# A change to a kernel

A Trainium2 kernel in Tile. Each change is traced through the code before it is run; then its result is given, and at the end why.

## The kernel

This version passes the check below. Parts that the changes do not touch are left out, as marked.

~~~python
from contextlib import ExitStack
from collections import deque
from heapq import heapify, heapreplace
from math import exp
from random import Random
import numpy as np
import concourse.bass as bass
import concourse.tile as tile
from concourse import mybir
F32 = mybir.dt.float32
F32R = mybir.dt.float32r
BF16 = mybir.dt.bfloat16
AF = mybir.ActivationFunctionType
ALU = mybir.AluOpType
AX = mybir.AxisListType
PSUM = bass.MemoryType.PSUM
DRAM = bass.MemoryType.DRAM
P = 128
D = 256
H = 16
C = 16
E = 8
HID = 128
QC = 512
TQ = QC // P
VW = 4 * (C + 1) + 15
EPS = 1e-5
SCALE = 1.0 / 16.0
BIG = 3e38
LEAD0 = 3
LEAD = 6
HORIZON = 46
COMMIT = 10
LATE = 0.01, 0.1, 16
TURNS = 60
NET = 6
BANKS = 7
class Plan:
    class Engine:
        def __init__(self, real, book):
            self.real, self.book = real, book
        def __getattr__(self, name):
            f = getattr(self.real, name)
            def call(*a, **k):
                r = f(*a, **k)
                aps = [x for x in list(a) + list(k.values()) if hasattr(x, "tensor")]
                self.book(name, aps[0], aps[1:], k)
                return r
            return call
    def __init__(self):
        self.clock = dict.fromkeys(("PE", "DVE", "ACT", "POOL", "SP"), 0.0)
        self.ready, self.read, self.before = {}, {}, {}
        self.rings = {}
        self.mode, self.drained, self.group, self.fresh = None, 0.0, [0.0, 0.0], [True, True]
    def wrap(self, key, real):
        return Plan.Engine(real, getattr(self, "book_" + key.lower()))
    def level(self):
        t = max(self.clock.values())
        self.clock = dict.fromkeys(self.clock, t)
        self.group = [t, t]
        for d in self.ready, self.read:
            for k in d:
                d[k] = min(d[k], t)
    def when(self, *tiles):
        return max([self.ready.get(x.tensor.name, 0.0) for x in tiles], default=0.0)
    def opened(self, ring, n, t):
        r = self.rings.setdefault(ring, [])
        if len(r) >= n:
            self.before[t.tensor.name] = r[-n]
        r.append(t.tensor.name)
        return t
    def free(self, ring, n):
        r = self.rings.get(ring, [])
        return self.read.get(r[-n], float("inf")) if len(r) >= n else 0.0
    def waits(self, out, ins, lat):
        w = max([self.ready.get(x.tensor.name, 0.0) + lat for x in ins], default=0.0)
        before = self.before.pop(out.tensor.name, None)
        return w if before is None else max(w, self.read.get(before, 0.0) + 55)
    def run(self, key, out, ins, ns, w, end):
        name = out.tensor.name
        t = max(self.clock[key], w)
        self.clock[key] = t + ns
        for x in ins:
            self.read[x.tensor.name] = max(self.read.get(x.tensor.name, 0.0), t + ns + end)
        self.ready[name] = max(self.ready.get(name, 0.0), t + ns + end)
        return t
# ... lines 87 to 119 left out
    def book_dve(self, name, out, ins, k):
        self.run("DVE", out, ins, 66 + 1.04 * max(x.free_size() for x in [out] + ins), self.waits(out, ins, 40), 85)
    def book_act(self, name, out, ins, k):
        self.run("ACT", out, ins, 20 + 0.875 * out.free_size() + 130 * (len(ins) - 1), self.waits(out, ins, 105), 105)
    def book_pool(self, name, out, ins, k):
        self.run("POOL", out, ins, 180 + 2.1 * out.free_size() + (800 if k or out.free_size() < 8 else 0), self.waits(out, ins, 60), 60)
    def book_sp(self, name, out, ins, k):
        self.run("SP", out, ins, 60, self.waits(out, ins, 100), 2300 + out.size() / 40)
class Ahead:
    def __init__(self):
        self.random = Random(1).random
    def run(self, seq, i, state):
        (pe, g0, g1, drained, f0, f1, mode, dve, act, ban, exps, free, nm, ns, na, no, vfree, ip, idd, late) = state
# ... lines 133 to 268 left out
        def again():
            nonlocal state
            k = 0
            while k < len(later):
                if self.run(later[k:k + 1], 0, state) is not None:
                    state = self.end
                    out.append(later.pop(k))
                    k = 0
                else:
                    k += 1
# ... lines 279 to 292 left out
        def mark(i):
            del marks[i + 1:]
            for k in range(i * step, n - step, step):
                self.run(seq[k:k + step], 0, marks[-1])
                marks.append(self.end)
# ... lines 298 to 300 left out
        for _ in range(turns):
# ... lines 302 to 325 left out
    cols, at, parts = {}, 0, []
    def put(name, a):
        nonlocal at
        a = np.broadcast_to(np.asarray(a, np.float32), (P, np.shape(a)[-1]))
        cols[name] = (at, at + a.shape[1])
        parts.append(a)
        at += a.shape[1]
# ... lines 333 to 347 left out
def pad_array(L):
    pad = np.zeros((32, L), np.float32)
    pad[15] = 1.0
    return pad
def body(tc, B, L, cols, x, wqkv, bqk, wst, bst, bv, wo, bo, wg, w1, w2, w3, sw1, sw2, sw3, ebias, cst, pad, out):
    nc = tc.nc
    plan = Plan()
    V, S, G, T = (plan.wrap(*x) for x in (("DVE", nc.vector), ("ACT", nc.scalar), ("POOL", nc.gpsimd), ("PE", nc.tensor)))
    Q = plan.wrap("SP", nc.sync)
    nchunk = B * L // QC
    NT = B * L // P
    NK = L // P
    NKC = L // QC
    NPER = L // QC
    MXS = 2 * 4 * 2 * NKC // NK
    ctx = ExitStack()
    pool = lambda name, bufs=1, space=None: ctx.enter_context(
        tc.tile_pool(name=name, bufs=bufs, **({"space": space} if space else {})))
    cp = pool("const")
    sb = pool("sb")
    ps_av = pool("ps_av", 1, PSUM)
    first_m = tc.tile_pool(name="first_m", bufs=3, space=PSUM)
    ps_m, ps_b = first_m.__enter__(), None
    dr = pool("dr", 1, DRAM)
    r2 = lambda a: a.rearrange("p a b -> p (a b)")
    def need(kind, ns=0, *tiles, more=0, act=940):
        return kind, ns, tiles, more, act
    def gate(open_):
        return "g", open_, (), 0, 0
    def mtile(name):
        if ps_b is None:
            return plan.opened("m", 3, ps_m.tile([P, 512], F32, tag="m", name=name))
        k = min(range(BANKS), key=lambda k: (plan.free(f"b{k}", 1), k))
        return plan.opened(f"b{k}", 1, ps_b.tile([P, 512], F32, tag=f"b{k}", name=name))
    stile = mtile
    def rows(t, c):
        return t[c * QC:(c + 1) * QC, :].rearrange("(t p) d -> p t d", p=P)
    f4s, f4_dead = [], {""}
    def f4(name, dt=F32):
        f4s.append(name)
        return sb.tile([P, 2, QC], dt, tag="f4", name=name, bufs=3)
    def f4_free(n):
        return all(x in f4_dead for x in ([""] * 3 + f4s)[-3:][:n])
    def hl(name, tag="hp", bufs=2):
        return [sb.tile([P, 2, QC], F32R, tag=tag, name=f"{name}{q}", bufs=bufs) for q in "hl"]
    xin = {}
    def load_x(ch, **kw):
        xin[ch] = sb.tile([P, TQ, D], F32, name=f"x_{ch}", **(kw or dict(tag="x", bufs=2)))
        Q.dma_start(xin[ch], rows(x, ch))
    load_x(0)
    cs = cp.tile([P, cst.shape[1]], F32, tag="cs", name="cs")
    K = {n: cs[:, a:b] for n, (a, b) in cols.items()}
    ident = K["ident"]
    def load_w(src, tag, bufs):
        tmp = sb.tile([P, 2, src.shape[1]], F32, tag=tag, name="wt", bufs=bufs)
        Q.dma_start(tmp, src.rearrange("(t p) n -> p t n", p=P))
        return tmp
    def split(name, tmp, out=None, eng=None):
        h, l = out or [cp.tile([P, 2, tmp.shape[2]], F32R, tag=f"{name}{q}", name=f"{name}{q}") for q in "hl"]
        S.copy(h, tmp)
        (eng or V).tensor_tensor(l, tmp, h.bitcast(F32), ALU.subtract)
        return h, l
    def small(name, src, shape):
        t = cp.tile(shape, F32, tag=name, name=name)
        Q.dma_start(t, src)
        return t
# ... lines 414 to 423 left out
    wob = sb.tile([P, 2, QC], F32, tag="et", name="wob", bufs=6)
# ... lines 425 to 427 left out
    def mm3(o, lhs, rhs, lsl, rsl):
        k = 0
        for t in range(2):
            for a, b in ((0, 0), (0, 1), (1, 0)):
                T.matmul(o, lhs[a][:, t, lsl], rhs[b][:, t, rsl], start=k == 0, stop=k == 5)
                k += 1
    def mm3g(o, lhs, rhs, lsl, rsl):
        k = 0
        for t in range(2):
            for a, b in ((0, 0), (0, 1), (1, 0)):
                T.matmul(o, lhs[a][:, t, lsl], rhs[b][:, t, rsl], start=k == 0, stop=k == 5)
                k += 1
            if t == 0:
                yield need("c2", 705)
    kst = [cp.tile([P, 2, L], F32R, tag=f"kst{i}", name=f"kst{i}") for i in range(2)]
    qst = [cp.tile([P, 2, QC], F32R, tag=f"qst{i}", name=f"qst{i}") for i in range(3)]
    kd = [dr.tile([H, 64, L], F32, tag=f"kd{i}", name=f"kd{i}") for i in range(B)]
    qd = [dr.tile([H, 64, L], F32, tag=f"qd{i}", name=f"qd{i}") for i in range(B)]
    vd = [dr.tile([P, 4, NK, VW], F32, tag=f"vd{i}", name=f"vd{i}") for i in range(B)]
    ad = [dr.tile([H, 32, L], F32, tag=f"ad{i}", name=f"ad{i}") for i in range(B)]
    resd = dr.tile([B * L, D], F32, tag="resd", name="resd")
    nhalf = cp.tile([P, TQ], F32, tag="nhalf", name="nhalf")
    V.memset(nhalf, -0.5)
    def fill_rows(t, r0, h0, h1, tok=slice(0, L)):
        src = pad[r0:r0 + 16, tok]
        Q.dma_start(t[h0:h1, 48:64, tok], src.unsqueeze(0).broadcast_to([h1 - h0, 16, src.shape[1]]))
    def layernorm(X, Y, name):
        st = sb.tile([P, TQ, 6], F32, tag="bnst", name=f"st_{name}", bufs=2)
        mv = sb.tile([P, TQ, 2], F32, tag="bnmv", name=f"mv_{name}", bufs=2)
        rs = sb.tile([P, 2, TQ], F32, tag="bnrs", name=f"rs_{name}", bufs=2)
# ... lines 458 to 470 left out
    def to_channels(src, name, keep=None, fast=False, out=None):
        h, l = out or hl(f"t_{name}")
        if not fast:
            for c in range(2):
                f = keep[:, c, :] if keep is not None else sb.tile([P, QC], F32, tag="qkf", name=f"f_{name}{c}", bufs=2)
                pt = stile(f"pt_{name}{c}")
                for i in range(TQ):
                    T.transpose(pt[:, i * P:(i + 1) * P], src[:, i, c * P:(c + 1) * P], ident)
                S.copy(f, pt)
                G.tensor_copy(h[:, c, :], f)
                G.tensor_tensor(l[:, c, :], f, h[:, c, :].bitcast(F32), ALU.subtract)
                if c == 0:
                    yield need("s1", 436, act=470)
            return h, l
        for c in range(2):
            pt = mtile(f"pt_{name}{c}")
            for i in range(TQ):
                T.transpose(pt[:, i * P:(i + 1) * P], src[:, i, c * P:(c + 1) * P], ident)
            S.copy(keep[:, c, :], pt)
            S.copy(h[:, c, :], pt)
            V.tensor_tensor(l[:, c, :], pt, h[:, c, :].bitcast(F32), ALU.subtract)
            yield
        return h, l
    mark = {}
    xTs = {}
    vts = [cp.tile([P, 4, 2, VW], F32, tag=f"vt{i}", name=f"vt{i}") for i in range(2)]
    for t in vts:
        G.memset(t, 1.0)
    def qk_proj(b, c, m, alloc=None):
# ... lines 500 to 511 left out
        hi = sb.tile([P, QC], F32R, tag="hi", name=f"hi_{n}", bufs=3)
        lo = sb.tile([P, QC], F32R, tag="lo", name=f"lo_{n}", bufs=3)
        f = sb.tile([P, QC], F32, tag="qkf", name=f"qkf_{n}", bufs=2)
        S.activation(f, pp, AF.Identity, bias=b_qk[:, m:m + 1])
        (S.copy if alloc else G.tensor_copy)(hi, f)
        mark["G"] = G.tensor_tensor(lo, f, hi.bitcast(F32), ALU.subtract).ins
# ... lines 518 to 521 left out
    def v_proj(b, c, half, alloc=None):
# ... lines 523 to 526 left out
        for j in range(2):
            i = 2 * half + j
            mm3(pv[:, j * D:(j + 1) * D], xT, w_v, slice(i * P, (i + 1) * P), slice(0, D))
            if not alloc and j == 0:
                yield need("c2", 705)
        if alloc:
            yield
        for j in range(2):
            S.copy(vt[:, :, j, 0:68].rearrange("p g (h c) -> p g h c", c=17)[:, :, :, 0:16],
                   pv[:, j * D:(j + 1) * D].rearrange("p (g h c) -> p g h c", g=4, c=16))
        k0 = c * TQ + 2 * half
        Q.dma_start(vd[b][:, :, k0:k0 + 2, :], vt)
    xls = {}
    def norm(b, c):
        n = f"{b}_{c}"
        xls[b, c] = sb.tile([P, TQ, D], F32, tag="xn" if b == 0 and c % 2 else "xl", name=f"xl_{n}", bufs=1)
        yield from layernorm(xin[b * NPER + c], xls[b, c], f"a{n}")
    def residual(b, c):
        ch = b * NPER + c
        X, xl = xin.pop(ch), xls[b, c]
        for i in range(TQ):
            G.tensor_tensor(X[:, i, :], X[:, i, :], xl[:, i, :], ALU.add)
            if i % 2:
                yield need("p", 1400)
        for i in range(TQ):
            G.tensor_tensor(X[:, i, :], X[:, i, :], b_o, ALU.add)
            if i % 2:
                yield need("p", 1400 if i == 1 else 0)
        Q.dma_start(rows(resd, ch), X)
    normed, turned_x, stored = set(), set((0, c) for c in range(NPER)), set((0, c) for c in range(NPER))
    def prev(b, c, n=1):
        k = b * NPER + c - n
        return k // NPER, k % NPER
    def qkv_first(b, c):
        yield gate(lambda: prev(b, c, 2) in stored)
        load_x(b * NPER + c)
        tok = slice(c * QC, (c + 1) * QC)
        fill_rows(kd[b], 0, 0, H, tok)
        fill_rows(qd[b], 16, 0, H, tok)
        yield gate(lambda: prev(b, c) in stored and prev(b, c) in turned_x)
        yield need("d", 420, xin[b * NPER + c], more=3)
        yield from norm(b, c)
        normed.add((b, c))
        sums.append(store(b, c))
    def store(b, c):
        yield need("p", 1400, xls[b, c])
        yield from residual(b, c)
        stored.add((b, c))
    def qkv(b, c):
        yield gate(lambda: (b, c) in normed)
        yield need("s1", 436, xls[b, c], more=1, act=470)
        xTs[b, c] = yield from to_channels(xls[b, c], f"x{b}_{c}", out=hl(f"t_x{b}_{c}", "hq"))
        turned_x.add((b, c))
        for k, m in enumerate((2, 3, 0, 1)):
            yield need("s2", 705, *xTs[b, c], more=5 - k, act=470 if k < 4 else 660)
            yield from qk_proj(b, c, m)
        for half in range(2):
            yield need("s2", 705, *xTs[b, c], more=1 - half, act=530)
            yield from v_proj(b, c, half)
        del xTs[b, c]
    oh = cp.tile([P, NT, 2, E], BF16, tag="oh", name="oh")
    wgt = cp.tile([P, NT, 2], F32, tag="wgt", name="wgt")
    RN = {b * NPER + c: f"{b}_{c}" for b in range(B) for c in range(NPER)}
    def route(ch, x2T):
        n = f"{ch}"
        r = lambda nm, shape, dt=F32: sb.tile(shape, dt, tag="r_" + nm, name=f"{nm}_{n}", bufs=1)
        yield need("m1", 300, x2T)
# ... lines 594 to 652 left out
    ah = cp.tile([P, 2, HID], F32R, tag="ah", name="ah")
    al = cp.tile([P, 2, HID], F32R, tag="al", name="al")
    abT = cp.tile([P, E, 8], F32, tag="abT", name="abT")
    acc8 = cp.tile([8, D], F32, tag="acc8", name="acc8")
    x8 = cp.tile([P, 2, 8], F32, tag="x8", name="x8")
    def tables():
        with tc.issue_after(mark["G"]):
            G.memset(ah.bitcast(F32), 0.0)
            G.memset(al.bitcast(F32), 0.0)
        aT = sb.tile([P, 2, E, 8], F32, tag="aT8", name="aT8", bufs=1)
        bT = sb.tile([P, E, 8], F32, tag="bT8", name="bT8", bufs=1)
        wes = {}
        def load(e):
            wes[e] = sb.tile([P, 2, 2, HID], F32, tag="x", name=f"we_{e}", bufs=2)
            for q in range(2):
                Q.dma_start(wes[e][:, q], (w1, w3)[q][e].rearrange("(t p) n -> p t n", p=P))
        load(0)
        for e in range(E):
            if e + 1 < E:
                load(e + 1)
            yield need("s1", 450, wes[e])
            pa = stile(f"ta{e}")
            for q in range(2):
                for t in range(2):
                    T.matmul(pa[:, 8 * q:8 * q + 8], wes[e][:, q, t, :], x8[:, t, :], start=t == 0, stop=t == 1)
            S.copy(aT[:, 0, e, :], pa[:, 0:8])
            S.copy(bT[:, e, :], pa[:, 8:16])
        yield need("p", 300, aT, bT)
        G.tensor_copy(aT[:, 1], aT[:, 0])
        G.tensor_tensor(abT, bT, aT[:, 0], ALU.mult)
        yield need("s1", 109, aT)
        pt = stile("tb")
        T.transpose(pt[:, 0:P], aT.rearrange("p d e j -> p (d e j)"), ident)
        for d in range(2):
            r0 = 64 * d
            S.copy(ah[r0:r0 + 64, d, :], pt[r0:r0 + 64, 0:P])
            V.tensor_tensor(al[r0:r0 + 64, d, :], pt[r0:r0 + 64, 0:P], ah[r0:r0 + 64, d, :].bitcast(F32), ALU.subtract)
        yield need("p")
    NR = 2 * NT
    NR0 = NR - 2 * TQ
    of = oh.rearrange("p t s e -> p (t s) e")
    wf = wgt.rearrange("p t s -> p (t s)")
    M = {}
    def moe_first():
        yield gate(lambda: not side)
        cs_ = sb.tile([P, 2, E], F32, tag="m_cs", name="m_cs", bufs=1)
        wsq = sb.tile([P, NR], F32, tag="m_wsq", name="m_wsq", bufs=1)
        oj = sb.tile([P, NR, E], F32, tag="xl", name="m_oj", bufs=1)
        M.update(cs=cs_, wsq=wsq, oj=oj)
        yield need("d", 2000)
        moe_rows(0, NR0, 0)
        yield need("p")
    def moe_rows(r0, r1, k):
        cs_, wsq, oj = M["cs"], M["wsq"], M["oj"]
        V.tensor_reduce(cs_[:, k, :], of[:, r0:r1, :].rearrange("p r e -> p e r"), AX.X, ALU.add)
        G.tensor_tensor(wsq[:, r0:r1], wf[:, r0:r1], wf[:, r0:r1], ALU.mult)
        G.tensor_tensor(oj[:, r0:r1, :], of[:, r0:r1, :], wsq[:, r0:r1].unsqueeze(2).broadcast_to([P, r1 - r0, E]), ALU.mult)
    def moe():
        moe_rows(NR0, NR, 1)
        cs_, oj = M["cs"], M["oj"]
        pc = mtile("m_pc")
        for k in range(2):
            T.matmul(pc[0:E, 0:P], cs_[:, k, :], K["ones"], start=k == 0, stop=k == 1)
        tot = sb.tile([E, P], F32, tag="mr", name="m_tot", bufs=2)
        V.tensor_copy(tot, pc[0:E, 0:P])
        cum = mtile("m_cum")
        T.matmul(cum[:, 0:E + 1], tot, K["below"][0:E, :], start=True, stop=True)
        ge = sb.tile([P, NR, E + 1], BF16, tag="vst", name="m_ge", bufs=2)
        oe = sb.tile([P, NR, E], BF16, tag="hq", name="m_oe", bufs=2)
        gb = sb.tile([P, E, 32], F32, tag="qkf", name="m_gb", bufs=2)
        G.memset(gb, 0.0)
        w_2 = []
        pg = ps_av.tile([P, QC], F32, tag="av", name="pg")
        GR = 8
        NG = NR // GR
        ows, oTs, ths = {}, {}, {}
        def ranges(r0, r1):
            n = r1 - r0
            V.tensor_tensor(ge[:, r0:r1], K["rows"][:, r0:r1].unsqueeze(2).broadcast_to([P, n, E + 1]),
                            cum[:, 0:E + 1].unsqueeze(1).broadcast_to([P, n, E + 1]), ALU.is_ge)
            V.tensor_tensor(oe[:, r0:r1], ge[:, r0:r1, 0:E], ge[:, r0:r1, 1:E + 1], ALU.subtract)
        def pick(g):
            sl = slice(g * GR, (g + 1) * GR)
            ob = sb.tile([P, GR, E, 8], BF16, tag="x", name=f"ob_{g}", bufs=2)
            ow = ows[g] = sb.tile([P, GR, E, 8], F32, tag="lo", name=f"ow_{g}", bufs=3)
            ee = oe[:, sl, :].unsqueeze(3).broadcast_to([P, GR, E, 8])
            V.tensor_tensor(ob, ee, of[:, sl, :].unsqueeze(2).broadcast_to([P, GR, E, 8]), ALU.mult)
            G.tensor_tensor(ow, ee, oj[:, sl, :].unsqueeze(2).broadcast_to([P, GR, E, 8]), ALU.mult)
            pt = mtile(f"mo_{g}")
            obf = ob.rearrange("p r e j -> p (r e j)")
            for q in range(GR // 2):
                T.matmul(pt[:, q * P:(q + 1) * P], obf[:, q * P:(q + 1) * P], identb, start=True, stop=True)
            oT = oTs[g] = sb.tile([P, GR // 2, P], F32R, tag="hi", name=f"oT_{g}", bufs=3)
            V.tensor_copy(r2(oT), pt)
        def hidden(g):
# ... lines 748 to 752 left out
            th = ths[g] = sb.tile([P, GR, HID], F32, tag="et", name=f"mth_{g}", bufs=6)
            r0 = g * GR
            for q in range(4):
                S.activation(th[:, q, :], pu[0][:, q * HID:(q + 1) * HID], AF.Sigmoid, scale=wf[:, r0 + q:r0 + q + 1])
            V.tensor_tensor(th[:, 4:8, :], pu[1].rearrange("p (q h) -> p q h", q=4),
                            wf[:, r0 + 4:r0 + 8].unsqueeze(2).broadcast_to([P, 4, HID]), ALU.mult)
            S.activation(r2(th[:, 4:8, :]), r2(th[:, 4:8, :]), AF.Sigmoid)
        def gather(g):
            th, ow = ths.pop(g), ows.pop(g)
            for q in range(GR):
                k = 64 * (q % 2)
                T.matmul(pg[k:k + 64, 0:HID], ow[:, q].rearrange("p e j -> p (e j)"), th[:, q, :],
                         start=g == 0 and q < 2, stop=g == NG - 1 and q >= GR - 2, tile_position=(0, k))
        STEP = 4
        for g in range(NG + 2):
            if g % STEP == 0 and g < NG:
                ranges(g * GR, min(NR, (g + STEP) * GR))
            if g < NG:
                pick(g)
            if 1 <= g <= NG:
                hidden(g - 1)
            if g >= 2:
                gather(g - 2)
            if g == NG // 2:
                for h in range(2):
                    w_2.append(f4(f"w2_{h}").rearrange("p t (e n) -> p (t e) n", n=D))
                    Q.dma_start(w_2[h], w2[4 * h:4 * h + 4].rearrange("e p n -> p e n"))
            yield
        sg = sb.tile([P, HID], F32, tag="mr", name="m_sg", bufs=2)
        V.tensor_copy(sg, pg[:, 0:HID])
        ph = mtile("m_ph")
        T.matmul(ph[:, 0:64], sg, K["pair"], start=True, stop=True)
        V.tensor_tensor(gb[:, :, 0:8], ph[:, 0:64].rearrange("p (e j) -> p e j", e=E), abT, ALU.mult)
        pr = mtile("m_pr")
        for e in range(E):
            k = 32 * (e % 4)
            T.matmul(pr[k:k + 32, 0:D], gb[:, e, :], w_2[e // 4][:, e % 4, :], start=e < 4, stop=e >= 4, tile_position=(0, k))
        s4 = sb.tile([P, D], F32, tag="qkf", name="m_s4", bufs=2)
# ... lines 791 to 797 left out
    def post_first(b, c, nh=H):
# ... lines 799 to 802 left out
        s1 = sb.tile([P, w], F32, tag="s1", name=f"s1_{n}", bufs=1)[0:nh * QC // w, :]
# ... lines 804 to 810 left out
        rd = dr.tile([H * QC], F32, tag="rd", name=f"rd_{n}", bufs=2)
# ... lines 812 to 820 left out
    def halves(b, c, ahl):
        yield gate(lambda: (b, c) in scaled)
        aT, parts = scaled.pop((b, c))
        yield need("p", 5200, aT)
        for t, np_ in parts:
            G.tensor_copy(ahl[0][0:np_, t, :], aT[0:np_, t, :])
            G.tensor_tensor(ahl[1][0:np_, t, :], aT[0:np_, t, :], ahl[0][0:np_, t, :].bitcast(F32), ALU.subtract)
        f4_dead.add(f"aT_{b}_{c}")
    def post_a(b, c, ahl=None, space=None):
        ch = b * NPER + c
        n = f"{b}_{c}"
        fast = ahl is not None
        R = sb.tile([P, TQ, D], F32, tag="r", name=f"res_{n}", bufs=1)
        Q.dma_start(R, rows(resd, ch))
        if not fast:
            ahl = hl(f"at_{n}")
            yield from halves(b, c, ahl)
            yield need("m2", 705, *ahl, R, more=1)
        x1 = sb.tile([P, TQ, D], F32, tag="x1", name=f"x1_{n}", bufs=2)
        for half in range(2):
            po = mtile(f"po_{n}_{half}")
            for j in range(2):
                i = 2 * half + j
                mm3(po[:, j * D:(j + 1) * D], ahl, W["w_o"], slice(i * P, (i + 1) * P), slice(0, D))
                if j == 0 and not fast:
                    yield need("c2", 705)
            V.tensor_tensor(r2(x1[:, 2 * half:2 * half + 2, :]), po, r2(R[:, 2 * half:2 * half + 2, :]), ALU.add)
            yield need("d", 420, x1) if half else need("m2", 705)
        x2 = sb.tile([P, TQ, D], F32, tag="xn", name=f"x2_{n}", bufs=1)
        yield from layernorm(x1, x2, f"b{n}")
        yield gate(lambda: f4_free(1))
        yield need("s1", 436, x2, more=1, act=470)
        x2T = f4(f"x2T_{n}")
        x2hl = yield from to_channels(x2, f"x2{n}", keep=x2T, fast=fast, out=space)
        return ch, n, x1, x2T, x2hl
    last = {}
    def post_last():
        last["ahl"] = hl("at_last")
        yield from halves(B - 1, NPER - 1, last["ahl"])
    def last_heads(ao):
        pt = mtile("lh0")
        for i in range(TQ):
            T.transpose(pt[:, i * P:(i + 1) * P], ao[:, i * P:(i + 1) * P], ident)
        p4 = pt.rearrange("p (t h w) -> p t h w", t=TQ, w=32)
        rc = sb.tile([P, TQ, 4], F32, tag="rc", name="rc", bufs=1)
        at = sb.tile([P, TQ, P], F32, tag="qkf", name="lh_at", bufs=2)
        G.memset(at, 0.0)
        V.reciprocal(rc, p4[:, :, :, 16])
        V.tensor_tensor(at[:, :, 64:].rearrange("p t (h c) -> p t h c", c=16), p4[:, :, :, 0:16],
                        rc.unsqueeze(3).broadcast_to([P, TQ, 4, 16]), ALU.mult)
        pt = mtile("lh1")
        for i in range(TQ):
            T.transpose(pt[:, i * P:(i + 1) * P], at[:, i, :], ident)
        h, l = last["ahl"]
        S.copy(h[64:, 1, :], pt[64:, :])
        V.tensor_tensor(l[64:, 1, :], pt[64:, :], h[64:, 1, :].bitcast(F32), ALU.subtract)
    def write(ch, x1):
        if ch == 0:
            S.copy(acc8, x1[0:8, 0, :])
            Q.dma_start(out[8:P, :], x1[8:P, 0, :])
            Q.dma_start(out[P:QC, :].rearrange("(t p) d -> p t d", p=P), x1[:, 1:, :])
        else:
            Q.dma_start(rows(out, ch), x1)
    def shared(ch, n, x1, x2T, x2hl):
        yield gate(lambda: f4_free(1))
        yield need("s2", 705, *x2hl, more=3)
        hT = f4(f"hT_{n}")
        ths = []
        for m in range(2):
            pa = stile(f"pa_{n}_{m}")
            yield from mm3g(pa, W["s_1"], x2hl, slice(m * P, (m + 1) * P), slice(0, QC))
            th = sb.tile([P, QC], F32, tag="sth", name=f"th_{n}_{m}", bufs=2)
            sg = sb.tile([P, QC], F32, tag="lo", name=f"sg_{n}_{m}", bufs=3)
            S.activation(th, pa, AF.Tanh, scale=0.5)
            S.copy(sg, pa)
            G.tensor_tensor(th, th, K["ones"][:, 0:1].broadcast_to([P, QC]), ALU.add)
            G.tensor_tensor(th, th, sg, ALU.mult)
            ths.append(th)
            yield need("s2", 705, more=2 - 2 * m)
            pb = stile(f"pb_{n}_{m}")
            yield from mm3g(pb, W["s_3"], x2hl, slice(m * P, (m + 1) * P), slice(0, QC))
            S.mul(hT[:, m, :], pb, 0.5)
            G.tensor_tensor(hT[:, m, :], hT[:, m, :], th, ALU.mult)
            if m == 0:
                yield need("s2", 705, more=1)
        yield need("p", 4600, hT)
        hhl = hl(f"hT_{n}")
        G.tensor_copy(r2(hhl[0]), r2(hT))
        G.tensor_tensor(r2(hhl[1]), r2(hT), r2(hhl[0]).bitcast(F32), ALU.subtract)
        f4_dead.add(f"hT_{n}")
        for half in range(2):
            yield need("m2", 705, *hhl, more=1 - half)
            pd = mtile(f"pd_{n}_{half}")
            for j in range(2):
                i = 2 * half + j
                mm3(pd[:, j * D:(j + 1) * D], hhl, W["s_2"], slice(i * P, (i + 1) * P), slice(0, D))
                if j == 0:
                    yield need("c2", 705)
            xv = r2(x1[:, 2 * half:2 * half + 2, :])
            V.tensor_tensor(xv, pd, xv, ALU.add)
        write(ch, x1)
    def post_b(ch, n, x1, x2T, x2hl, rt, eng=G, hhl=None):
        hT = f4(f"hT_{n}")
        hhl = hhl or hl(f"hT_{n}")
        for m in range(2):
            pa = mtile(f"pa_{n}_{m}")
            mm3(pa, W["s_1"], x2hl, slice(m * P, (m + 1) * P), slice(0, QC))
            th = sb.tile([P, QC], F32, tag="sth", name=f"th_{n}_{m}", bufs=2)
            S.activation(th, pa, AF.Tanh, scale=0.5)
            if eng is G:
                yield
            if eng is None:
                S.copy(hT[:, m, :], pa)
                G.tensor_tensor(th, th, K["ones"][:, 0:1].broadcast_to([P, QC]), ALU.add)
                G.tensor_tensor(th, th, hT[:, m, :], ALU.mult)
            else:
                V.scalar_tensor_tensor(th, th, 1.0, pa, ALU.add, ALU.mult)
            yield
            next(rt, None)
            yield
            pb = mtile(f"pb_{n}_{m}")
            mm3(pb, W["s_3"], x2hl, slice(m * P, (m + 1) * P), slice(0, QC))
            if eng is None:
                S.mul(hT[:, m, :], pb, 0.5)
                G.tensor_tensor(hT[:, m, :], hT[:, m, :], th, ALU.mult)
            else:
                V.scalar_tensor_tensor(hT[:, m, :], pb, 0.5, th, ALU.mult, ALU.mult)
            S.copy(hhl[0][:, m, :], hT[:, m, :])
            (eng or G).tensor_tensor(hhl[1][:, m, :], hT[:, m, :], hhl[0][:, m, :].bitcast(F32), ALU.subtract)
            yield
            next(rt, None)
            yield
        yield
        for half in range(2):
            pd = mtile(f"pd_{n}_{half}")
            for j in range(2):
                i = 2 * half + j
                mm3(pd[:, j * D:(j + 1) * D], hhl, W["s_2"], slice(i * P, (i + 1) * P), slice(0, D))
            xv = r2(x1[:, 2 * half:2 * half + 2, :])
            V.tensor_tensor(xv, pd, xv, ALU.add)
            yield
        write(ch, x1)
    def spare(i):
        t = kst[1 - kslot[kset[-1]]][:, i // 2, (i % 2) * 2 * QC:(i % 2 + 1) * 2 * QC]
        return t.rearrange("p (t n) -> p t n", t=2)
    def post(b, c):
        p = yield from post_a(b, c)
        ch, x2T = p[0], p[3]
        if ch == 0:
            G.tensor_copy(x8, x2T[:, :, 0:8])
            if B == 1:
                queue.append(tables())
        side.append(route(ch, x2T))
        yield from shared(*p)
    def finish():
        def front():
            p = last["q"] = yield from post_a(B - 1, NPER - 1, last["ahl"], (spare(0), spare(1)))
            yield from route(p[0], p[3])
            yield from moe()
        def behind():
            while "q" not in last:
                yield
            yield from post_b(*last["q"], iter(()), None)
        live = [front(), behind()]
        while live:
            for g in list(live):
                try:
                    next(g)
                except StopIteration:
                    live.remove(g)
    queue, posts, side, norms, sums, firsts = (deque() for _ in range(6))
    done = {}
    posted = []
    todo = [8, 0]
    first_need = need("p")
    wants = {}
    units = [(b, g, c) for b in range(B - 1) for g in range(4) for c in range(NPER)]
    units += [(B - 1, g, c) for g in (3, 2, 1, 0) for c in range(NPER - 1)] + [(B - 1, g, NPER - 1) for g in range(4)]
    fresh = [u == 0 or units[u][:2] != units[u - 1][:2] for u in range(len(units))]
    kset = np.cumsum(fresh) - 1
    kslot = [int(k % 2) for k in range(kset[-1] + 1)]
# ... lines 1002 to 1004 left out
    def kq(u, p):
        s = kslot[kset[u]]
        if s == 2:
            return lambda r0, r1, k0, k1: spare_k[k0 // QC][r0:r1, p, k0 % QC:k0 % QC + k1 - k0], qst[u % 3][:, p, :]
        return lambda r0, r1, k0, k1: kst[s][r0:r1, p, k0:k1], qst[u % 3][:, p, :]
    def load_unit(u):
        b, g, c = units[u]
        if fresh[u] and u != len(units) - 3:
            src = kd[b][4 * g:4 * g + 4].rearrange("(p h) r n -> (h r) p n", p=2)
            if kslot[kset[u]] == 2:
                spare_k.extend(hl("k_hq", "hq"))
                spare_k.extend(sb.tile([P, 2, QC], F32R, tag="x", name=f"k_x{i}", bufs=2) for i in range(2))
                for i in range(4):
# ... lines 1018 to 1022 left out
    def load_v(u):
        b, g, c = units[u]
        if fresh[u]:
            vst[kset[u]] = sb.tile([P, NK, VW], F32, tag="vst", name=f"vst_{kset[u]}", bufs=2)
            mark["D"] = Q.dma_start(vst[kset[u]], vd[b][:, g]).ins
    turned = set()
    mms = [cp.tile([P, 32], F32R, tag=f"mm{i}", name=f"mm{i}") for i in range(2)]
# ... lines 1030 to 1032 left out
    def mx_stream():
        for u in range(len(units)):
            ms = sb.tile([P, 4, TQ, NKC], F32, tag="ms", name=f"ms_{u}", bufs=2)
# ... lines 1036 to 1052 left out
    def finish_mx(u, ms):
        mm = mms[u % 2]
        V.tensor_reduce(mm[:, 0:4 * TQ], ms.rearrange("p h q k -> p (h q) k"), AX.X, ALU.max, negate=True)
        mt = sb.tile([P, 32], F32, tag="mt", name=f"mt_{u}", bufs=2)
        V.transpose(mt, mm.bitcast(F32))
        to = qst[u % 3].bitcast(F32).rearrange("(j r) p (a n) -> j r p a n", j=2, n=P)[:, 63]
        for b in range(4):
            Q.dma_start(to[:, :, :, 32 * b:32 * b + 32], mt[32 * b:32 * b + 4 * TQ])
        turned.add(u)
    def finish_unit(u, av):
# ... lines 1063 to 1065 left out
        def out_():
            ao = sb.tile([P, QC], F32, tag="ao", name=f"ao_{u}", bufs=1)
# ... lines 1068 to 1081 left out
    ps_p = tc.tile_pool(name="ps_p", bufs=4, space=PSUM)
    ps_p4 = ps_p.__enter__()
    def alloc(name):
        return ps_p4.tile([P, 512], F32, tag="p", name=name)
    def run(gen):
        for _ in gen:
            pass
    def stack(c, q, p, dst):
        n = f"{q}{c}{p}"
        ps = alloc(f"sk_{n}")
        mm3(ps, first[q], xTs[0, c], slice(p * P, (p + 1) * P), slice(0, QC))
        yield
        f = sb.tile([P, QC], F32, tag="qkf", name=f"sf_{n}", bufs=2)
        hi = sb.tile([P, QC], F32R, tag="hi", name=f"sh_{n}", bufs=3)
        S.activation(f, ps, AF.Identity, bias=b_st[:, 2 * q + p:2 * q + p + 1])
        S.copy(hi, f)
        yield
        V.scalar_tensor_tensor(dst, hi.bitcast(F32), b_st[:, 4 + q:5 + q], f, ALU.mult, ALU.add)
    def key_stack(c, p):
        return stack(c, 0, p, kst[0][:, p, c * QC:(c + 1) * QC])
    def parts_of(name, tmp):
        t = sb.tile([P, 2, 2, D], F32R, tag="et", name=name, bufs=6)
        return split(name, tmp, (t[:, 0], t[:, 1]))
    def turn_half(c, half):
# ... lines 1106 to 1115 left out
        else:
            f = sb.tile([P, QC], F32, tag="lo", name=f"f_x0_{c}{half}", bufs=3)
            S.copy(f, pt)
            G.tensor_tensor(l, f, h.bitcast(F32), ALU.subtract)
    def bias_o():
        pb0 = alloc("bo")
        for t in range(2):
            T.matmul(pb0[:, :D], wob[:, t, D:D + P], wob[:, t, 0:D], start=t == 0, stop=t == 1)
        yield
        V.tensor_tensor(b_o, pb0[:, :D], b_o, ALU.add)
    def spread_q():
        for p in range(2):
            for j in range(2):
                r = slice(64 * j, 64 * j + 64)
                S.copy(qz[p][r, j, :], qst[0][r, p, :].bitcast(F32))
                yield
    def steps(gen, n=1):
        for _ in range(n):
            next(gen, None)
    def weave(*jobs):
        for k in range(16):
            next(mxs)
            for gen, at in jobs:
                if k in at:
                    next(gen, None)
        for gen, at in jobs:
            run(gen)
# ... lines 1143 to 1158 left out
    W = {}
    ENG = mybir.EngineType
    ordered = tc.manual_schedule(engines={ENG.Activation})
    ordered.__enter__()
    with tc.manual_schedule(engines={ENG.PE, ENG.DVE, ENG.Pool}):
        for i in range(2):
            qz.append(sb.tile([P, 2, QC], F32R, tag="et", name=f"qz{i}", bufs=6))
# ... lines 1166 to 1168 left out
        th = [turn_half(0, h) for h in range(2)]
# ... lines 1170 to 1172 left out
        w_v = cp.tile([P, 2, D], F32R, tag="w_vh", name="w_vh"), cp.tile([P, 2, D], F32R, tag="w_vl", name="w_vl")
# ... lines 1174 to 1176 left out
        for _ in range(2):
# ... lines 1178 to 1217 left out
    ps_b = pool("ps_b", 1, PSUM)
    def rest():
        for c, m in [(c, m) for m in (1, 3) for c in range(4)]:
            yield need("s2", 705, *xTs[0, c], more=3 - c, act=470)
            yield from qk_proj(0, c, m)
        for c in range(4):
            del xTs[0, c]
    def fill(i, h0, h1):
        with tc.issue_after(mark["D"]):
            fill_rows(kd[i], 0, h0, h1)
            fill_rows(qd[i], 16, h0, h1)
        yield need("p")
    def setup():
        G.memset(w_g, 0.0)
        G.tensor_copy(identb, ident)
        Q.dma_start(w_g[:, :, 0:E], wg.rearrange("(t p) n -> p t n", p=P))
        Q.dma_start(e_b, ebias.partition_broadcast(P))
        for n, src in (("w_o", wo), ("s_1", sw1), ("s_3", sw3), ("s_2", sw2)):
            t = load_w(src, "sth", 2)
            yield need("a", 530, t)
            W[n] = split(n, t, eng=G)
        with tc.issue_after(mark["D"]):
            fill_rows(kd[0], 0, 0, 4)
    w_g = cp.tile([P, 2, 32], F32, tag="w_g", name="w_g")
    e_b = cp.tile([P, E], F32, tag="e_b", name="e_b")
    identb = cp.tile([P, P], BF16, tag="identb", name="identb")
    INF = float("inf")
    NS = len(units) * NK
    nm, ns, na = (NK + LEAD0) * MXS, 0, 0
    NM = NS * MXS
    loaded, valued = {0, 1}, {0}
    es, et_free = {}, {}
    av = None
    nqkv = {}
    def enter(u):
        b, g, c = units[u]
        if u == 1:
            posts.append(setup())
        if u == 4 * NPER * (B - 1) - 8:
            queue.append(tables())
            todo[0] += 9
    def loads():
        u, kt = ns // (4 * NK), ns // 4 % NK
        v = len(loaded)
        if v < len(units) and (v < u + 2 or v == u + 2 and kt >= 4):
            b, g, _ = units[v]
            w = max([k for k in range(v) if kset[k] != kset[v] and kslot[kset[k]] == kslot[kset[v]]], default=-1)
            if w < u and (nqkv[b] if b else others if g > 1 else None) not in queue:
                load_unit(v)
                loaded.add(v)
        if kt >= NK // 2 and u + 1 < len(units) and u + 1 not in valued:
            load_v(u + 1)
            valued.add(u + 1)
    def do_m():
        nonlocal nm
        nm += 1
        next(mxs)
    def do_s():
        nonlocal ns
        u, kt, p, j = ns // (4 * NK), ns // 4 % NK, ns // 2 % 2, ns % 2
        if ns % (4 * NK) == 0:
            enter(u)
        kt_, qt_ = kq(u, p)
        st = stile(f"st_{u}_{kt}_{p}{j}")
        T.matmul(st, kt_(64 * j, 64 * j + 64, kt * P, (kt + 1) * P), qt_[64 * j:64 * j + 64, :], start=True, stop=True)
        if j == 0:
            es[ns // 2] = plan.opened("e", NET, sb.tile([P, 2, QC], F32, tag="et", name=f"et_{u}_{kt}_{p}", bufs=NET))
        et = es[ns // 2]
# ... lines 1286 to 1288 left out
    def do_a():
        nonlocal na, av
        u, kt = na // NK, na % NK
        if kt == 0:
            av = plan.opened("v", 1, ps_av.tile([P, QC], F32, tag="av", name=f"av_{u}"))
# ... lines 1294 to 1303 left out
    def step(jobs):
        g = jobs[0]
        if wants.get(id(g), first_need)[0] in ("m1", "m2", "s1", "s2"):
            todo[jobs is not queue] -= 1
        try:
            wants[id(g)] = next(g) or first_need
        except StopIteration:
            wants.pop(id(g), None)
            jobs.popleft()
    def heads():
        for jobs in (side, sums, norms, firsts) + ((queue, posts) if due() > 0.5 * rate() else (posts, queue)):
            if jobs:
                yield wants.get(id(jobs[0]), first_need), (lambda jobs=jobs: step(jobs))
# ... lines 1317 to 1330 left out
    def heavy(kinds, late=0):
        t = plan.clock["PE"]
        for n, go in heads():
            if n[0][0] in kinds and plan.when(*n[2]) <= (max(t, plan.clock["DVE"]) if n[0] == "d" else t) + late:
                return n, go
    def lights():
        while True:
            go, _ = light()
            if not go:
                return
            go()
    def do_p():
        nonlocal owed
        x = heavy("ms", 400)
        if not x:
            return
        x[1]()
        owed -= 1
        if x[0][0][1] == "2":
            lights()
            heavy("c", INF)[1]()
# ... lines 1352 to 1400 left out
    def rate():
        done = made / NK
        r = (sum(todo) + 12 * max(0, nchunk - 1 - len(posted)) + len(units) - done) / max(0.5, len(units) - SPARE - done)
        return max(r / NK, due())
    def due():
        done = made / NK
        return max([(todo[0] - 32 * (B - 1 - b) + 16 * b - SOON - done) / max(1.0, 16 * b - SOON - done)
                    for b in range(1, B) if nqkv[b] in queue], default=0.0) / NK
# ... lines 1409 to 1411 left out
        m_max, _, _, blocks, pieces = search.limits
# ... lines 1413 to 1443 left out
    LAG, SOON, SPARE = 2, 2.5, 1.5
# ... lines 1445 to 1456 left out
        for _ in fill(0, h, 2 * h):
            pass
    plan.level()
    with tc.manual_schedule(engines={ENG.PE, ENG.DVE, ENG.Pool}):
# ... lines 1461 to 1489 left out
        step(next(r for r in rows_ if r and (wants.get(id(r[0]), first_need)[0] != "g" or wants[id(r[0])][1]())))
    ao = sb.tile([P, QC], F32, tag="ao", name="ao_last", bufs=1)
# ... lines 1492 to 1495 left out
def stack_bias(b):
    t = np.zeros((2, 2, 2, 4, 16), np.float32)
    for q, b0 in enumerate((256, 0)):
        t[q, :, :, 0:3] = b[b0:b0 + 64].reshape(2, 2, 1, 16)
    t[0, :, :, 3, 15] = 1.0
    r = np.arange(P) % 64 // 16
    return np.concatenate([t.reshape(4, P).T] + [-(r == k)[:, None].astype(np.float32) for k in (2, 1)], 1)
def stack_weights(w):
    t = np.zeros((2, 4, 4, 16, D), np.float32)
    for q, b0 in enumerate((256, 0)):
        t[q, :, 0:3] = w[b0:b0 + 64].reshape(4, 1, 16, D)
    return t.reshape(2, D, D).transpose(0, 2, 1)
# ... lines 1508 to 1531 left out
def kernel(**inputs):
# ... lines 1533 to 1535 left out
    B, L, _ = inputs["L0_attn_x"].shape
    a, cols = _layout(inputs, B, L)
    nc = bacc.Bacc("TRN2", target_bir_lowering=False, num_devices=1)
    args = {n: nc.dram_tensor(n, v.shape, mybir.dt.from_np(v.dtype), kind="ExternalInput").ap() for n, v in a.items()}
    out = nc.dram_tensor("out", (B * L, D), F32, kind="ExternalOutput").ap()
# ... lines 1541 to 1545 left out
~~~

## The check

Each version is built for the chip and then run in the instruction-level simulator with its race detector on. The run must end, and the outputs must be finite and agree with the reference within bounds. A version can fail by a data race, a semaphore race, a deadlock, NaN or inf, wrong values, a read of memory that it has not written, or a refusal by the build. The simulator fills memory that was never written with NaN and refuses most reads of bytes that still belong to an earlier tile. Tile gives a tile its slot at its first write; tiles of one tag take their slots in the order in which the code first writes them, while other ready work may be reordered; a deadlock over slots is found when the kernel is built.

## Change 1, to the kernel above

~~~diff
--- before.py
+++ after.py
@@ -33,6 +33,7 @@
 COMMIT = 10
 LATE = 0.01, 0.1, 16
 TURNS = 60
+WARM = 1.5
 NET = 6
 BANKS = 7
 class Plan:
@@ -558,7 +559,7 @@
         k = b * NPER + c - n
         return k // NPER, k % NPER
     def qkv_first(b, c):
-        yield gate(lambda: prev(b, c, 2) in stored)
+        yield gate(lambda: prev(b, c, 2) in stored and ns > 4 * NK * WARM)
         load_x(b * NPER + c)
         tok = slice(c * QC, (c + 1) * QC)
         fill_rows(kd[b], 0, 0, H, tok)
@@ -717,6 +718,8 @@
         V.tensor_copy(tot, pc[0:E, 0:P])
         cum = mtile("m_cum")
         T.matmul(cum[:, 0:E + 1], tot, K["below"][0:E, :], start=True, stop=True)
+        cm = sb.tile([P, E + 1], F32, tag="m_cm", name="m_cm", bufs=1)
+        V.tensor_copy(cm, cum[:, 0:E + 1])
         ge = sb.tile([P, NR, E + 1], BF16, tag="vst", name="m_ge", bufs=2)
         oe = sb.tile([P, NR, E], BF16, tag="hq", name="m_oe", bufs=2)
         gb = sb.tile([P, E, 32], F32, tag="qkf", name="m_gb", bufs=2)
@@ -729,7 +732,7 @@
         def ranges(r0, r1):
             n = r1 - r0
             V.tensor_tensor(ge[:, r0:r1], K["rows"][:, r0:r1].unsqueeze(2).broadcast_to([P, n, E + 1]),
-                            cum[:, 0:E + 1].unsqueeze(1).broadcast_to([P, n, E + 1]), ALU.is_ge)
+                            cm.unsqueeze(1).broadcast_to([P, n, E + 1]), ALU.is_ge)
             V.tensor_tensor(oe[:, r0:r1], ge[:, r0:r1, 0:E], ge[:, r0:r1, 1:E + 1], ALU.subtract)
         def pick(g):
             sl = slice(g * GR, (g + 1) * GR)
@@ -765,6 +768,7 @@
                          start=g == 0 and q < 2, stop=g == NG - 1 and q >= GR - 2, tile_position=(0, k))
         STEP = 4
         for g in range(NG + 2):
+            last["at"] = g
             if g % STEP == 0 and g < NG:
                 ranges(g * GR, min(NR, (g + STEP) * GR))
             if g < NG:
@@ -853,7 +857,7 @@
         x2T = f4(f"x2T_{n}")
         x2hl = yield from to_channels(x2, f"x2{n}", keep=x2T, fast=fast, out=space)
         return ch, n, x1, x2T, x2hl
-    last = {}
+    last = {"at": -1}
     def post_last():
         last["ahl"] = hl("at_last")
         yield from halves(B - 1, NPER - 1, last["ahl"])
@@ -919,38 +923,31 @@
             xv = r2(x1[:, 2 * half:2 * half + 2, :])
             V.tensor_tensor(xv, pd, xv, ALU.add)
         write(ch, x1)
-    def post_b(ch, n, x1, x2T, x2hl, rt, eng=G, hhl=None):
-        hT = f4(f"hT_{n}")
-        hhl = hhl or hl(f"hT_{n}")
+    def post_b(ch, n, x1, x2T, x2hl):
+        hT, hhl = f4(f"hT_{n}"), hl(f"hT_{n}")
+        g2 = sb.tile([P, 2, QC], F32, tag="et", name=f"g2_{n}", bufs=6)
+        ths = [sb.tile([P, QC], F32, tag="sth", name=f"th_{n}_{m}", bufs=2) for m in range(2)]
         for m in range(2):
             pa = mtile(f"pa_{n}_{m}")
             mm3(pa, W["s_1"], x2hl, slice(m * P, (m + 1) * P), slice(0, QC))
-            th = sb.tile([P, QC], F32, tag="sth", name=f"th_{n}_{m}", bufs=2)
-            S.activation(th, pa, AF.Tanh, scale=0.5)
-            if eng is G:
-                yield
-            if eng is None:
-                S.copy(hT[:, m, :], pa)
-                G.tensor_tensor(th, th, K["ones"][:, 0:1].broadcast_to([P, QC]), ALU.add)
-                G.tensor_tensor(th, th, hT[:, m, :], ALU.mult)
-            else:
-                V.scalar_tensor_tensor(th, th, 1.0, pa, ALU.add, ALU.mult)
-            yield
-            next(rt, None)
+            S.activation(ths[m], pa, AF.Tanh, scale=0.5)
+            S.copy(hT[:, m, :], pa)
             yield
             pb = mtile(f"pb_{n}_{m}")
             mm3(pb, W["s_3"], x2hl, slice(m * P, (m + 1) * P), slice(0, QC))
-            if eng is None:
-                S.mul(hT[:, m, :], pb, 0.5)
-                G.tensor_tensor(hT[:, m, :], hT[:, m, :], th, ALU.mult)
-            else:
-                V.scalar_tensor_tensor(hT[:, m, :], pb, 0.5, th, ALU.mult, ALU.mult)
-            S.copy(hhl[0][:, m, :], hT[:, m, :])
-            (eng or G).tensor_tensor(hhl[1][:, m, :], hT[:, m, :], hhl[0][:, m, :].bitcast(F32), ALU.subtract)
+            S.mul(g2[:, m, :], pb, 0.5)
             yield
-            next(rt, None)
+        while last["at"] < 0:
             yield
-        yield
+        for m in range(2):
+            G.tensor_tensor(ths[m], ths[m], K["ones"][:, 0:1].broadcast_to([P, QC]), ALU.add)
+            G.tensor_tensor(ths[m], ths[m], hT[:, m, :], ALU.mult)
+            G.tensor_tensor(g2[:, m, :], g2[:, m, :], ths[m], ALU.mult)
+            S.copy(hhl[0][:, m, :], g2[:, m, :])
+            G.tensor_tensor(hhl[1][:, m, :], g2[:, m, :], hhl[0][:, m, :].bitcast(F32), ALU.subtract)
+            yield
+        while last["at"] < 3:
+            yield
         for half in range(2):
             pd = mtile(f"pd_{n}_{half}")
             for j in range(2):
@@ -980,14 +977,15 @@
         def behind():
             while "q" not in last:
                 yield
-            yield from post_b(*last["q"], iter(()), None)
+            yield from post_b(*last["q"])
         live = [front(), behind()]
-        while live:
-            for g in list(live):
-                try:
-                    next(g)
-                except StopIteration:
-                    live.remove(g)
+        with tc.manual_schedule(engines={ENG.Pool, ENG.DVE, ENG.PE, ENG.Activation}):
+            while live:
+                for g in list(live):
+                    try:
+                        next(g)
+                    except StopIteration:
+                        live.remove(g)
     queue, posts, side, norms, sums, firsts = (deque() for _ in range(6))
     done = {}
     posted = []
@@ -1251,7 +1249,7 @@
     nqkv = {}
     def enter(u):
         b, g, c = units[u]
-        if u == 1:
+        if u == 2:
             posts.append(setup())
         if u == 4 * NPER * (B - 1) - 8:
             queue.append(tables())
~~~

### Trace

1. The diff, hunk by hunk.
- `WARM = 1.5`: a constant.
- `qkv_first` gate: adds `ns > 4 * NK * WARM`; delays `load_x` (tag "x", bufs 2) and `fill_rows` into `kd[b]`, `qd[b]`.
- `cm`: new SBUF tile [128, 9] fp32, tag "m_cm", copied by VectorE from PSUM `cum`.
- `ranges`: reads `cm` instead of `cum`.
- `last["at"] = g`, `last = {"at": -1}`: trace-time progress of `moe`.
- `post_b`: new `g2` on tag "et" (bufs 6), both `ths` on "sth" (bufs 2) live together, GpSimd work held until `last["at"] >= 0`, `pd` matmuls until `>= 3`.
- `finish`: wrapped in `tc.manual_schedule` for Pool, DVE, PE, Activation.
- `enter`: `setup()` queued at `u == 2` instead of `u == 1`.

2. Sizes. `rest` loops `c in range(4)`, so NPER = 4, L = 2048, NK = 16. One unit is `4 * NK` = 64 score steps, and the gate opens at `ns` = 97, in unit 1. B is not printed.

3. Can the gate stay shut for ever? `do_s` advances `ns` through unit 1 from operands of batch 0 (`loaded = {0, 1}`), and `loads` holds a unit on `nqkv[b]` only for `b > 0`, first at unit 16. So `ns` passes 96 without batch 1. The scheduler loop is left out and is not traced. The printed lines show a delay, not a cycle.

4. Does the later `setup()` leave a read unwritten? It writes `W["w_o"]`, `W["s_1"]`, `W["s_3"]`, `W["s_2"]`, `w_g`, `e_b`, `identb` and `fill_rows(kd[0], 0, 0, 4)`. Readers of `W` are in `post_a` and `shared`, which need all 16 heads of a chunk. For B > 1, chunk (0,0) has its last group at u = 12, ten units after u = 2. `kd[0]` heads 0 to 3 are loaded for g = 0 only at unit 0, which `stack` writes straight into `kst[0]`; units 1 to 3 are not `fresh`. With B = 1 the order is g = 3, 2, 1, 0, so g = 0 is loaded at u = 9. `issue_after(mark["D"])` finds `mark["D"]` already set by `load_v` as before. Each write precedes its first read.

5. `cm`. `T.matmul(cum[:, 0:E + 1], ...)` with `start=True` writes columns 0 to 8 on 128 partitions, and `V.tensor_copy(cm, cum[:, 0:E + 1])` reads exactly those. VectorE reading PSUM and writing fp32 SBUF is legal. In `ranges` both inputs are now SBUF: `K["rows"]` and `cm`, both starting at partition 0. The Trainium skill, "VectorE: DVE Perf Modes", ties the hang and the refusal to two SBUF inputs with different starts; here both start at 0. The values equal the old ones. `cum` now has its last read at once, so its bank is released before `mo_0`.

6. Arithmetic of `post_b`. Old, with `eng is None`: th = (tanh(pa/2) + 1) * pa, hT = 0.5 * pb * th, then hi and lo from hT. New: `hT[:, m]` = pa, `g2[:, m]` = 0.5 * pb, `ths[m]` = (ths + 1) * hT, `g2` = g2 * ths, hi and lo from `g2`. Same product, same order of roundings. `pa` and `pb` are read only by ScalarE; GpSimd touches `ths`, `hT`, `g2`, `hhl`, all SBUF. Both halves of `g2`, `hT` and `ths` are written in the first loop before the second reads them.

7. Interleave by rounds. `behind` starts once `last["q"]` is set, inside the `next` that enters `route`. Rounds 1 to 4 trace `pa_0`, `pb_0`, `pa_1`, `pb_1`, each bank read by ScalarE in the same round, so each is released before later `mtile` calls. `route` is left out, so its number of yields is unknown. `moe` has no printed yield before its loop: one `next` runs the prologue and g = 0, sets `at = 0`, and then m = 0 is traced; after g = 1, m = 1; after g = 2 a bare yield; after g = 3 half 0; after g = 4 half 1; after g = 5 `write`. `at` stops at NG + 1, with NG = NR / 8 = 4B, so at least 5 and both loops end.

8. Slots on "et" (6): does `g2` close a cycle? `g2` is first written in round 2 and last read at m = 1, after g = 1. Its predecessor six back is an attention `et` tile whose readers were traced before `finish`. Then `mth_0` (g = 1), `mth_1` (g = 2), up to `mth_4` take the other five slots; `mth_5` at g = 6 needs a slot again, with `g2` last read five rounds earlier in trace. `mth_g` is released by `gather(g)` at loop g + 2, so at most three tiles are live. Any "et" use in the left-out lines of `hidden` is not traced.

9. Slots on "f4" (3). Order: aT and rb of the last chunk, `x2T`, `hT`, then `w2_0`, `w2_1` at g = NG // 2. `hT` reuses a slot whose readers were traced earlier. `w2_0` takes the aT slot, and `w2_1` the slot of `x2T`, last read in `route`. `hT` keeps its slot until m = 1, and no tile waits on it.

10. Slots on "hp" (2). `hhl` follows `last["ahl"]`, last read by the `po` matmuls in `post_a`. `x2hl` lives in `spare(0)`, `spare(1)`, outside this tag. `S.copy(hhl[0]...)` then `G.tensor_tensor(hhl[1]...)` keeps h before l. On "sth" (2), `ths[0]` and `ths[1]` take both slots; their predecessors belong to `shared` of an earlier chunk, traced before. `route` uses "r_" tags in its printed line.

11. Fixed order on four engines: can it deadlock? If `manual_schedule` keeps trace order, every data wait points to an instruction traced earlier, and steps 8 to 10 show the slot waits on "et", "f4", "hp" and "sth" pointing earlier too. Neighbours on Pool: `ow_0`, five-step m = 0 chain, `ow_1`, m = 1 chain. The chain waits on ScalarE's `hhl[0]` copy, which waits on Pool's `g2` product just before; ScalarE's next work, the sigmoids of `hidden(0)`, comes after in trace. On PE, `pd_0` at g = 3 waits on `hhl[1]`, traced at g = 1. `ow` on "lo" (3): `ow_3` waits for `gather(0)` at g = 2, earlier. The banks of `pd`, `mo_g` are read in the round they are written.

12. The new context sits beside `ordered`, a manual schedule for Activation entered by hand. Whether `ordered` is still open at `finish`, and whether nesting the same engine is accepted, lies in left-out lines. The removed `next(rt, None)` and yields carried no device waits; Tile derives those from the accesses. SBUF grows by `cm` alone, 36 bytes a partition before padding; `g2` has the 4 KiB shape of the tag.

13. Weighing. No printed line gives a race, an unwritten read or changed values. The riskiest new access is `g2` holding an "et" slot into the `moe` loop under fixed engine order; it is closed by `G.tensor_tensor(hhl[1][:, m, :], g2[:, m, :], ...)` at m = 1, traced before `mth_5` needs a slot. Remaining risk is a slot deadlock from the altered schedule in left-out code, or the nested context. The forecast is that it passes.

Verdict before the run: it passes the check (chance of passing: 77 in 100).

### Result

The version passed the check.

## Why change 1 passed

A near version deadlocked:

~~~text
DeadlockException: Deadlock detected!
Tile mu_11_37947 (needed by I-37952, InstMatmult from kernel.py::46) is waiting for a slot of tag 'b6' of pool 'ps_b' (bufs=1); all of that tag's slots are held by m_cum_37877.
Tile pd_3_3_1_38059 (needed by I-38060, InstMatmult from kernel.py::46) is waiting for a slot of tag 'b4' of pool 'ps_b' (bufs=1); all of that tag's slots are held by mu_21_37983.
If the tiles on a line above must be live at the same time, raise bufs= for their tag or give some of them another tag.
  line 1537, in kernel: with tile.TileContext(nc) as tc:
~~~

From that version to this one:

~~~diff
--- before.py
+++ after.py
@@ -719,4 +719,6 @@
         cum = mtile("m_cum")
         T.matmul(cum[:, 0:E + 1], tot, K["below"][0:E, :], start=True, stop=True)
+        cm = sb.tile([P, E + 1], F32, tag="m_cm", name="m_cm", bufs=1)
+        V.tensor_copy(cm, cum[:, 0:E + 1])
         ge = sb.tile([P, NR, E + 1], BF16, tag="vst", name="m_ge", bufs=2)
         oe = sb.tile([P, NR, E], BF16, tag="hq", name="m_oe", bufs=2)
@@ -731,5 +733,5 @@
             n = r1 - r0
             V.tensor_tensor(ge[:, r0:r1], K["rows"][:, r0:r1].unsqueeze(2).broadcast_to([P, n, E + 1]),
-                            cum[:, 0:E + 1].unsqueeze(1).broadcast_to([P, n, E + 1]), ALU.is_ge)
+                            cm.unsqueeze(1).broadcast_to([P, n, E + 1]), ALU.is_ge)
             V.tensor_tensor(oe[:, r0:r1], ge[:, r0:r1, 0:E], ge[:, r0:r1, 1:E + 1], ALU.subtract)
         def pick(g):
@@ -978,5 +980,5 @@
             yield from post_b(*last["q"])
         live = [front(), behind()]
-        with tc.manual_schedule(engines={ENG.Pool, ENG.DVE}):
+        with tc.manual_schedule(engines={ENG.Pool, ENG.DVE, ENG.PE, ENG.Activation}):
             while live:
                 for g in list(live):
~~~

The easiest place to break was the PSUM tile `cum`. Each bank tag of `ps_b` has one slot, and `mtile` picks the bank with the smallest `plan.free`, which is the time of the reads traced so far. `ranges` runs again at every `g % STEP == 0` with `g < NG`, so `cum` already looks free after the first call while later `ranges` calls still read it. In the near version `mtile` gave bank `b6` to `mu_11`: the message says it waits for that tag, "held by m_cum". Releasing `cum` needs the last `ranges` on VectorE. Under `manual_schedule` for Pool and DVE that call stands behind VectorE work traced earlier, likely the `V.tensor_tensor(th[:, 4:8, :], pu[1]...)` of `hidden`, which needs the stalled matmul; the lines that allocate `mu_11` are left out. The message's second line, `pd_3_3_1` waiting for `b4` held by `mu_21`, is not traced here. The build found the cycle, so no program reached a chip.

`V.tensor_copy(cm, cum[:, 0:E + 1])` is now the only reader of `cum` and follows its matmul directly, so a later `mtile` tile on that bank waits only on a read traced earlier, and `ranges` reads SBUF. The rule comes from the message and the code: a slot is held until its tile's last use, which for `cum` is the last read.

The original kernel also read `cum` in `ranges`, but its `finish` had no `manual_schedule` of its own, so the later `ranges` could likely move ahead. Either hunk without the other: not run.

The trace in hindsight. Step 5 decided it: "`cum` now has its last read at once", though it gave the line as a side remark, and step 13 ranked `g2` on "et" as the riskiest access instead. Two slips did not affect the verdict. Step 4 lists the readers of `W` as `post_a` and `shared` and misses `post_b`, which reads `W["s_1"]`, `W["s_3"]` and `W["s_2"]` in `finish`. Step 11 puts a "five-step" chain on Pool, where four steps run on Pool and the fifth is ScalarE's `S.copy(hhl[0][:, m, :], g2[:, m, :])`. The "sth" claim of step 10 holds on the printed lines, and step 9's "`w2_0` takes the aT slot" holds for the order it assumes, with aT allocated in left-out lines. Steps 3, 7, 8 and 12 rested on left-out lines (scheduler loop, `route`, `hidden`, `ordered`). The pass settles the gate, the new `manual_schedule` and the slot order at build.

To carry over. When a change fixes engine order over a loop, check every tile in a one-slot tag whose reads are spread across the loop: if a later tile can be given that tag before the last read is traced, the wait points forward in trace and can close a cycle.
